# A change to a kernel

A Trainium2 kernel in raw Bass. Each change is traced through the code before it is run; then its result is given, and at the end why.

## The inputs

From the reference program:

~~~python
kernel_name = 'mk_metaformer_d2_conv_nchw512_r4_7f288f'
~~~

The reference program's inputs, by name, type and shape:

~~~text
x: float32 [8, 128, 16, 16]
L0_conv_w_qkv: float32 [384, 128, 1, 1]
L0_conv_w_dw: float32 [384, 1, 5, 5]
L0_conv_w_pw: float32 [384, 8, 1, 1]
L0_conv_w_proj: float32 [128, 256, 1, 1]
L0_conv_bn_gamma: float32 [128]
L0_conv_bn_beta: float32 [128]
L0_conv_bn_mean: float32 [128]
L0_conv_bn_var: float32 [128]
L0_ffn_gate_w: float32 [8, 128]
L0_ffn_w1: float32 [8, 128, 512]
L0_ffn_b1: float32 [8, 512]
L0_ffn_w2: float32 [8, 512, 128]
L0_ffn_b2: float32 [8, 128]
L1_conv_wq: float32 [128, 128]
L1_conv_bq: float32 [128]
L1_conv_wk: float32 [128, 128]
L1_conv_bk: float32 [128]
L1_conv_wv: float32 [128, 128]
L1_conv_bv: float32 [128]
L1_conv_wo: float32 [128, 128]
L1_conv_bo: float32 [128]
L1_ffn_router_w: float32 [16, 128]
L1_ffn_gate_w: float32 [16, 128, 256]
L1_ffn_up_w: float32 [16, 128, 256]
L1_ffn_down_w: float32 [16, 256, 128]
~~~

## The kernel

This version passes the check below. Parts that the changes do not touch are left out, as marked.

~~~python
from contextlib import ExitStack
import concourse.bass as bass
from concourse import mybir
F32 = mybir.dt.float32
F16 = mybir.dt.float16
I32 = mybir.dt.int32
ALU = mybir.AluOpType
ACT = mybir.ActivationFunctionType
AX = mybir.AxisListType
C = 128
B, HW = 8, 16
S = HW * HW
T = B * S
CH = 512
NCH = T // CH
TT = T // 128
# ... lines 17 to 20 left out
NG = 3 * C // G8
GT = C // G8
NH = C // HD
# ... lines 24 to 33 left out
E1, F1 = 16, 256
# ... lines 35 to 40 left out
NB = 2 * T // 128
def item_count(experts):
    return NB + experts - 1
NI0, NI1 = item_count(E0), item_count(E1)
def turned_by(n):
    return min(NB, 1 + 3 * n // 2)
ATT_SCALE = float(C) ** -0.5
V_BANKS = (6, 7, 2, 3)
P_BANKS = (3, 6)
MASKED = -1e30
def metaformer(nc, x, w_qkv, w_dw, w_pw, w_proj, bn_gamma, bn_beta, bn_mean, bn_var,
               gate_w, w1, b1, w2, b2, wq, bq, wk, bk, wv, bv, wo, bo,
               router_w, gate_ws, up_ws, down_ws, out):
    x_v = x.rearrange("b c h w -> c b (h w)")
    out_v = out.rearrange("b c h w -> c b (h w)")
    tok_dram = [nc.dram_tensor(f"tok{r}", (T, C), F32, kind="Internal").ap() for r in range(2)]
    y_dram = [nc.dram_tensor(f"y{r}", (2 * T, C), F32, kind="Internal").ap() for r in range(2)]
    ctx = ExitStack()
    with ctx:
        def sb(name, shape, dt=F32, own=ctx):
            return own.enter_context(nc.sbuf_tensor(name, shape, dt))
        def sem(name):
            return ctx.enter_context(nc.semaphore(name))
        bank = [ctx.enter_context(nc.psum_tensor(f"bank{i}", [128, CH], F32)) for i in range(8)]
        ident = sb("ident", [128, 128])
        center = sb("center", [128, 128])
        mean_w = sb("mean_w", [128, 1])
        ones = sb("ones", [128, 128])
# ... lines 69 to 74 stand in the diff
        item_id = sb("item_id", [128, NI1])
        passed = sb("passed", [128, NI1, E1 - 1])
        blk16 = sb("blk16", [128, 128])
        rank = sb("rank", [128, E1])
        eps = sb("eps", [128, 3])
        act_scratch = sb("act_scratch", [128, 1])
        (W_Q, W_K, W_V, W_P0, W_P1, W_AQ, W_AK, W_AV, W_AO, W_SM) = range(10)
        wT = sb("wT", [128, 10, 128])
        SM = {n: i for i, n in enumerate(
            ["gamma", "beta", "mean", "var", "bq", "bk", "bv", "bo"])}
        ROUT0, ROUT1 = 8, 8 + E0
        B1ROW = ROUT1 + E1
        SMROWS = B1ROW + E0 * M0
        bn = sb("bn", [128, 4])
        def vec(name):
            return wT[:, W_SM, SM[name]:SM[name] + 1]
        xs = sb("xs", [128, T])
        wide = sb("wide", [128, 2 * T])
        xn, xc = wide[:, 0:T], wide[:, T:2 * T]
        y_acc = wide
        ln_sq = sb("ln_sq", [128, T])
        ln_r = sb("ln_r", [128, 2, TT])
        ln_diag = sb("ln_diag", [128, 2, 4, 128])
        tok_ss = sb("tok_ss", [128, TT])
        tok_std = sb("tok_std", [128, TT])
        tok_lg = sb("tok_lg", [128, TT, E1])
        tok_inv = sb("tok_inv", [128, TT])
# ... lines 102 to 107 stand in the diff
        item = sb("item", [128, 5, NI1])
# ... lines 109 to 116 stand in the diff
        token = [sb(f"token{r}", [128, NB], I32) for r in range(2)]
        items = [sb(f"items{r}", [1, 2, NI1 + 1], I32) for r in range(2)]
        place_of = sb("place_of", [128, NB], I32)
        conv_ctx = ExitStack()
        cmap = sb("cmap", [128, 3, GT, HW * B], F32, conv_ctx)
        cw = sb("cw", [128, CWR, GU, KS, 128], F32, conv_ctx)
        conv_out = sb("conv_out", [128, 2, GU, HW * B], F32, conv_ctx)
        dw_band = sb("dw_band", [128, KS, NG, HW], F32, conv_ctx)
        pw_in = sb("pw_in", [128, G8, NG], F32, conv_ctx)
        heads_raw = [sb(f"heads{t}", [128, HW, HW, B], F32, conv_ctx) for t in range(3)]
        q_relu = sb("q_relu", [128, HW, HW, B], F32, conv_ctx)
        heads_agg = [heads_raw[0]] + [t[:, :].rearrange("p (x y b) -> p x y b", x=HW, y=HW) for t in (xn, ln_sq)]
        kvT = sb("kvT", [128, 2, 4, 132], F32, conv_ctx)
        kvm = sb("kvm", [128, B, 128 + NH], F32, conv_ctx)
        den = sb("den", [128, 2, 2, 2, NH], F32, conv_ctx)
        att_rows = sb("att_rows", [128, 2, 2, 128], F32, conv_ctx)
        wraw = sb("wraw", [128, 10, 128], F32, conv_ctx)
        dw_raw = sb("dw_raw", [NG, G8, KS, KS], F32, conv_ctx)
        pw_raw = sb("pw_raw", [NG, G8, G8], F32, conv_ctx)
# ... lines 136 to 143 left out
        sq_q = sb("sq_q", [128, T], F32, mid_ctx)
        sq_k = sb("sq_k", [128, T], F32, mid_ctx)
# ... lines 146 to 153 left out
        w_down0 = sb("w_down0", [128, E0 * M0 * C], F32, moe_ctx)
        b2_all = sb("b2_all", [128, E0 * C], F32, moe_ctx)
        hot_ctx = ExitStack()
        place_hot = sb("place_hot", [128, 128, 2 * TT], F16, hot_ctx)
        block_val = sb("block_val", [128, NB, 2 * TT], F16, hot_ctx)
        block_hot = sb("block_hot", [128, NB, 2 * TT], F16, hot_ctx)
        hot_ctx.close()
        x_cols = sb("x_cols", [128, NB * 128], F32, moe_ctx)
        x_rows = sb("x_rows", [128, RING, C], F32, moe_ctx)
        y_part = sb("y_part", [128, 2, C], F32, moe_ctx)
# ... lines 164 to 166 left out
        w_up1 = sb("w_up1", [128, E1 * 2 * F1], F32, moe_ctx)
        w_down1 = sb("w_down1", [128, E1 * 2 * C], F32, moe_ctx)
# ... lines 169 to 181 left out
        tables = sem("tables")
# ... lines 183 to 194 left out
        rt_chain, rt_diff, rt_exp = sem("rt_chain"), sem("rt_diff"), sem("rt_exp")
        router_mm, router_out = sem("router_mm"), sem("router_out")
        tok_logits, tok_sqd = sem("tok_logits"), sem("tok_sqd")
        tok_root, tok_scale = sem("tok_root"), sem("tok_scale")
        rt_mask, rt_prefix, rt_place, rt_value = sem("rt_mask"), sem("rt_prefix"), sem("rt_place"), sem("rt_value")
        rt_weights, rt_totals, rt_tiles_in = sem("rt_weights"), sem("rt_totals"), sem("rt_tiles_in")
        acc_zero = sem("acc_zero")
        rt_inverse, rt_table = sem("rt_inverse"), sem("rt_table")
        rows_mm, rows_copied = sem("rows_mm"), sem("rows_copied")
# ... lines 204 to 236 left out
        def build_weights(engine, u, i):
# ... lines 238 to 242 left out
            engine.tensor_tensor(
                cw[:, u % CWR, i, :, :].rearrange("p k (o x) -> p k o x", x=HW),
                pw_in[:, :, g].unsqueeze(1).unsqueeze(3).broadcast_to([128, KS, G8, HW]),
                dw_band[:, :, g, :].unsqueeze(2).broadcast_to([128, KS, G8, HW]),
                ALU.mult).then_inc(cw_built[i % 2], 1)
        IN_BOUNDS = "experts are counts of E - 1 comparisons, and a block is an item's number less its expert, kept in range"
# ... lines 249 to 251 left out
        def engine_values(which, table, most):
            return nc.values_load_multi_w_load_instructions(
                table, engines=(which,), min_val=0, max_val=most,
                skip_runtime_bounds_check_because=IN_BOUNDS)[1]
        ROW_BANKS = ((4, 5, 6, 7, 2, 3), (4, 5, 6, 2, 7, 3))
        def row_tile(r, i):
            n = C + (E0, E1)[r]
            return bank[ROW_BANKS[r][i // 3]][:, (i % 3) * n:(i % 3 + 1) * n]
        ROW_GROUPS = [range(3 * g, min(3 * g + 3, TT)) for g in range(6)]
# ... lines 261 to 263 left out
        def _(sp):
# ... lines 265 to 267 left out
            def rows_store(r):
                for c in range(NCH):
                    sp.wait_ge(rows_copied, TT * r + 4 * c + 4)
                    sp.dma_start(tok_dram[r][c * CH:(c + 1) * CH, :].rearrange("(t p) c -> p t c", p=128),
                                 chunk(ln_sq, c).rearrange("p (t c) -> p t c", c=C)).then_inc(rows_out[r], 16)
            def y_load(r):
                sp.wait_ge(moe[r].scattered, 16 * NB)
                for c in range(NCH):
                    for k, dst in enumerate((xc, ln_sq)):
                        sp.dma_start(chunk(dst, c).rearrange("p (t c) -> p t c", c=C),
                                     y_dram[r][k * T + c * CH:k * T + (c + 1) * CH, :]
# ... lines 279 to 283 left out
            for i, v in enumerate((bn_gamma, bn_beta, bn_mean, bn_var, bq, bk, bv, bo)):
                sp.dma_start(wraw[i:i + 1, W_SM, :], v.rearrange("(a n) -> a n", a=1)).then_inc(w_in, 16)
            sp.dma_start(wraw[ROUT0:ROUT0 + E0, W_SM, :], gate_w).then_inc(w_in, 16)
            sp.dma_start(wraw[ROUT1:ROUT1 + E1, W_SM, :], router_w).then_inc(w_in, 16)
# ... lines 288 to 312 left out
            sp.dma_start(w_down0[:, :].rearrange("p (e h) -> p e h", h=C), w2.rearrange("e (k p) h -> p (e k) h", p=128))\
                .then_inc(moe_w[0], 16)
            sp.wait_ge(x1_ready, NCH)
            sp.dma_start(b2_all[:, :], b2.rearrange("(a e) f -> a (e f)", a=1).broadcast_to([128, E0 * C]))\
                .then_inc(moe_w[0], 16)
            rows_store(0)
            w_up1_v = w_up1[:, :].rearrange("p (e g f) -> p e g f", e=E1, g=2)
            w_down1_v = w_down1[:, :].rearrange("p (e k h) -> p e k h", e=E1, k=2)
            for i in range(W1_LOADS):
                es = slice(i * E1 // W1_LOADS, (i + 1) * E1 // W1_LOADS)
# ... lines 323 to 337 left out
        def _(pool):
            pool.memset(ident[:, :], 0.0).then_inc(norm_consts, 1)
            pool.memset(center[:, :], -1.0 / C).then_inc(norm_consts, 1)
            pool.memset(mean_w[:, :], 1.0 / C).then_inc(norm_consts, 1)
            pool.memset(ones[:, :], 1.0).then_inc(norm_consts, 1)
            for i, v in enumerate((LN_C_EPS, LN_T_EPS, BN_EPS)):
# ... lines 344 to 347 left out
            pool.affine_select(out=center[:, :], in_=center[:, :], compare_op=ALU.not_equal, fill=1.0 - 1.0 / C,
# ... lines 349 to 359 left out
            pool.affine_select(out=band[0:G8 * KS, :, :, :], in_=band[0:G8 * KS, :, :, :], compare_op=ALU.is_ge, fill=0.0,
# ... lines 361 to 363 left out
            pool.affine_select(out=band[0:G8 * KS, :, :, :], in_=band[0:G8 * KS, :, :, :], compare_op=ALU.is_ge, fill=0.0,
                               base=KS - 1 - EDGE, pattern=[[1, HW], [0, G8], [-1, HW]], channel_multiplier=0)\
                .then_inc(consts, 1)
            pool.memset(blk16[:, :], 1.0).then_inc(att_consts, 1)
            pool.wait_ge(att_consts, 1)
            v = blk16[:, :].rearrange("p (g i) -> p g i", i=HD)
            pool.affine_select(out=v, in_=v, compare_op=ALU.is_ge, fill=0.0, base=0,
                               pattern=[[-HD, 128 // HD], [0, HD]], channel_multiplier=1).then_inc(att_consts, 1)
            pool.wait_ge(att_consts, 2)
            pool.affine_select(out=v, in_=v, compare_op=ALU.is_ge, fill=0.0, base=HD - 1,
                               pattern=[[HD, 128 // HD], [0, HD]], channel_multiplier=-1).then_inc(att_consts, 1)
            pool.memset(kvT[:, :, :, 128:129], 1.0).then_inc(kv_ones, 1)
            for e in range(E1):
                pool.memset(rank[:, e:e + 1], float(E1 - e)).then_inc(tables, 1)
            pool.memset(before[:, :], 1.0).then_inc(tables, 1)
            pool.wait_ge(tables, E1 + 1)
            pool.affine_select(out=before[:, :], in_=before[:, :], compare_op=ALU.is_gt, fill=0.0, base=0,
                               pattern=[[1, 128]], channel_multiplier=-1).then_inc(tables, 1)
            def table(out, pattern, base, step):
# ... lines 383 to 388 stand in the diff
            table(item_id[:, :], [[1, NI1]], 0, 0)
# ... lines 390 to 396 stand in the diff
                               base=TT, pattern=[[-128, 2], [TT, E1]], channel_multiplier=-1).then_inc(tables, 1)
            pool.wait_ge(band_out, 9)
            for u in range(len(UNITS)):
                for i in (0, 2):
                    build_weights(pool, u, i)
            def moe_pool(r, E):
                m = moe[r]
# ... lines 404 to 410 stand in the diff
                    pool.indirect_dma_start(
# ... lines 412 to 418 stand in the diff
                        out=y_dram[r], in_=y_acc[:, s * C:(s + 1) * C], in_offset=None,
                        out_offset=bass.IndirectOffsetOnAxis(ap=dest[r][:, s:s + 1], axis=0))\
                        .then_inc(m.scattered, 16)
            moe_pool(0, E0)
            moe_pool(1, E1)
        @block.scalar
        def _(act):
            def tile_rows(w):
                return w.rearrange("(h t d) k -> t h d k", t=3, d=HD)
            qkv_rows = tile_rows(w_qkv.rearrange("o i h w -> o (i h w)"))
            for t in ORDER:
                act.dma_start(wraw[:, W_Q + t, :], qkv_rows[t]).then_inc(qkv_in, 16)
            def load_table(func):
                act.activation(act_scratch[:, :], eps[:, 0:1], func)
            def ln_roots(n, e, between=None):
                load_table(ACT.Sqrt)
                for c in range(NCH):
                    act.wait_ge(ln_cent, NCH * n + c + 1)
# ... lines 437 to 444 left out
            def turn_dw():
                act.wait_ge(qkv_in, 16 * 5)
                act.activation(dw_row[:, :, :, :].rearrange("g k i c -> g i k c"), dw_raw[:, :, :, :], ACT.Copy)\
                    .then_inc(dw_rows_in, 1)
            ln_roots(0, 0, turn_dw)
            def heads(n, t):
                for c in range(NCH):
                    act.wait_ge(qkv_mm, NCH * n + c + 1)
                    src = bank[c][:, :].rearrange("p (b y x) -> p b y x", b=2, y=HW)
                    def to(m):
                        return m[:, :, :, 2 * c:2 * c + 2].rearrange("p x y b -> p b y x")
                    if t == 0:
                        act.activation(to(q_relu), src, ACT.Relu).then_inc(q_relued, 1)
                    act.activation(to(heads_raw[t]), src, ACT.Copy).then_inc(head_a, 1)
            heads(0, ORDER[0])
            for k in range(9):
                act.wait_ge(band_mm, k + 1)
                if k < 8:
                    act.activation(dw_band[:, :, :, 2 * k:2 * k + 2].rearrange("p k g x -> p x (k g)"),
                                   bank[4 + k % 4][:, 0:2 * KS * NG].rearrange("p (x n) -> p x n", x=2),
                                   ACT.Copy).then_inc(band_out, 1)
                else:
                    act.activation(pw_in[:, :, :].rearrange("p o g -> p (o g)"), bank[4][:, 0:G8 * NG],
                                   ACT.Copy).then_inc(band_out, 1)
# ... lines 469 to 472 left out
            def kv_copy(h, b):
# ... lines 474 to 479 left out
                src = bank[2 + i % 2][:, :].rearrange("p (j q) -> p j q", j=4)
                act.activation(kvT[:, i % 2, 0:2, 0:128], src[:, 0:2, :], ACT.Relu)
                act.activation(kvT[:, i % 2, 2:4, 0:128], src[:, 2:4, :], ACT.Copy).then_inc(kv_copied, 1)
            def att_copy(h, b):
                i = h * B + b
                act.wait_ge(att_turned, i + 1)
                act.activation(att[h][:, b * S:(b + 1) * S].rearrange("p (y x) -> p x y", x=HW),
                               bank[4 + (i + 1) % 2][:, S:2 * S].rearrange("p (x y) -> p x y", x=HW),
                               ACT.Copy).then_inc(att_out, 1)
            for s in range(GU * len(UNITS)):
# ... lines 490 to 496 left out
                if u == LAST:
# ... lines 498 to 501 left out
                    act.activation(conv_out[:, LAST % 2, i, :], bank[(LAST + i) % 2][:, i * 128:(i + 1) * 128],
                                   ACT.Relu if UNITS[LAST][0] == 0 else ACT.Copy).then_inc(conv_copied, 1)
# ... lines 504 to 506 left out
                elif s % GU == GU - 1:
                    act.wait_ge(conv_mm, u + 1)
                    if u >= 2:
                        act.wait_ge(conv_sent[u % 2], 16 * GU * (u // 2))
                    act.activation(conv_out[:, u % 2, :, :], bank[u % 2][:, :].rearrange("p (g n) -> p g n", g=GU),
                                   ACT.Relu if UNITS[u][0] == 0 else ACT.Copy).then_inc(conv_copied, 1)
                    act.wait_ge(conv_copied, u + 1)
                    for i in (0, 2):
                        conv_send(act, u, i)
            for b in range(B):
                att_copy(1, b)
            def token_scales(r):
                E = (E0, E1)[r]
                load_table(ACT.Sqrt)
                def squares(tiles):
                    for i in tiles:
                        act.activation(ln_sq[:, i * 128:(i + 1) * 128], row_tile(r, i)[:, 0:C], ACT.Square,
                                       accum_out=tok_ss[:, i:i + 1]).then_inc(tok_sqd, 1)
                def roots(h):
                    act.wait_ge(tok_sqd, TT * r + 8 * h + 8)
                    act.activation(tok_std[:, 8 * h:8 * h + 8], tok_ss[:, 8 * h:8 * h + 8], ACT.Sqrt,
# ... lines 528 to 556 stand in the diff
                        if n % LOADS == 0:
                            es = item_load(act, mybir.EngineType.Activation, r, EXPERT, n, NI, E - 1)
                        e = es[n % LOADS]
                        if n >= 3:
                            act.wait_ge(m.up, n - 2)
                        act.activation(w_block[:, n % 3, :], w_up0[:, bass.ds(e * F0, F0)], ACT.Copy).then_inc(m.w, 1)
                    for k in range(turned_by(n - 1) if n else 0, turned_by(n)):
                        act.wait_ge(m.turned, k + 1)
                        act.activation(x_cols[:, k * 128:(k + 1) * 128], bank[k % 2][:, 0:128], ACT.Copy)\
                            .then_inc(m.x_copied, 1)
                    if n >= 1:
                        j = n - 1
                        if r == 0:
                            act.wait_ge(m.h_in, j + 1)
                            if j >= 2:
                                act.wait_ge(m.down, j - 1)
                            act.activation(h_cols[:, j % 2, :], h_in[:, j % 2, :], ACT.Gelu_apprx_tanh)\
                                .then_inc(m.act, 1)
                        else:
# ... lines 576 to 580 left out
            def weigh_first(r):
                act.wait_ge(rt_weights, r + 1)
                for i in range(TT):
                    if i % 4 == 0:
                        act.wait_ge(y_in[i // 4], 32 * (r + 1))
                    act.activation(xc[:, i * 128:(i + 1) * 128], xc[:, i * 128:(i + 1) * 128], ACT.Copy,
# ... lines 587 to 594 left out
            for c in range(NCH):
                for j, (dst, b) in enumerate(((sq_q, "bq"), (sq_k, "bk"))):
# ... lines 597 to 599 left out
            for i in range(B + 2):
                if i < B:
                    st = sq_st[:, i % 3, :, :]
                    act.wait_ge(sq_max, i + 1)
                    act.activation(st[:, 1, :], st[:, 0, :], ACT.Copy, scale=-ATT_SCALE).then_inc(sq_nmax, 1)
# ... lines 605 to 611 left out
                if i >= 2:
# ... lines 613 to 616 left out
                    act.activation(sq_pT[:, k % 2, :, :],
                                   bank[P_BANKS[k % 2]][:, :].rearrange("p (m n) -> p m n", m=2),
                                   ACT.Copy).then_inc(sq_copied, 1)
# ... lines 620 to 622 left out
            moe_act(1, E1, NI1)
            weigh_first(1)
        @block.vector
        def _(dve):
            def ln_scale(n, between=None):
# ... lines 628 to 630 left out
                for c in range(NCH + 1):
                    if c == 2 and between:
                        between()
                    if c < NCH:
# ... lines 635 to 637 left out
                        dve.reciprocal(inv, std).then_inc(ln_inv, 1)
# ... lines 639 to 641 left out
                        dve.tensor_tensor(ln_diag[:, c % 2, :, :],
                                          ident[:, :].unsqueeze(1).broadcast_to([128, 4, 128]),
                                          inv.unsqueeze(2).broadcast_to([128, 4, 128]), ALU.mult)\
                            .then_inc(ln_inv, 1)
                    if c >= 1:
                        g = NCH * n + c - 1
                        dve.wait_ge(ln_spread, g + 1)
                        dve.tensor_tensor(chunk(xn, c - 1), chunk(xc, c - 1), bank[3 + c][:, :], ALU.mult)\
# ... lines 650 to 667 left out
            def mask(h, b):
# ... lines 669 to 673 left out
                dve.tensor_tensor(kvm[:, b, 0:128], kv[:, 0:128], blk16[:, :], ALU.mult)
                dve.tensor_scalar(kvm[:, b, 128:128 + NH], blk16[:, 0:128:HD], kv[:, 128:129], None,
                                  ALU.mult).then_inc(kv_masked, 1)
            def divide(h, b):
# ... lines 678 to 681 left out
                dve.tensor_scalar(d0, nd[:, :, 128:128 + NH], DIV_EPS, None, ALU.add).then_inc(den_step, 1)
                dve.wait_ge(den_step, 2 * i + 1)
                dve.reciprocal(d1, d0).then_inc(den_step, 1)
# ... lines 685 to 687 left out
                dve.tensor_tensor(att_rows[:, i % 2, :, :].rearrange("p j (h d) -> p j h d", d=HD),
                                  nd[:, :, 0:128].rearrange("p j (h d) -> p j h d", d=HD),
                                  d1.unsqueeze(3).broadcast_to([128, 2, NH, HD]), ALU.mult)\
# ... lines 691 to 696 left out
            for s in range(GU * len(UNITS)):
                if s == 2:
                    dve.wait_ge(router_mm, 1)
                    dve.tensor_copy(tok_w[:, 0, C:C + E0], bank[7][:, 0:E0])
                    dve.tensor_copy(tok_w[:, 1, C:C + E1], bank[7][:, E0:E0 + E1]).then_inc(router_out, 1)
                    for i in range(2):
                        dve.tensor_copy(tok_w[:, i, 0:C], center[:, :]).then_inc(router_out, 1)
# ... lines 704 to 712 left out
            dve.reciprocal(bn[:, 1:2], bn[:, 0:1]).then_inc(bn_step, 1)
            dve.wait_ge(bn_step, 2)
            dve.tensor_tensor(bn[:, 2:3], vec("gamma"), bn[:, 1:2], ALU.mult).then_inc(bn_step, 1)
            dve.wait_ge(bn_step, 3)
            dve.tensor_tensor(bn[:, 3:4], vec("mean"), bn[:, 2:3], ALU.mult).then_inc(bn_step, 1)
            dve.wait_ge(bn_step, 4)
            dve.tensor_tensor(bn[:, 3:4], vec("beta"), bn[:, 3:4], ALU.subtract).then_inc(bn_step, 1)
            dve.wait_ge(bn_step, 5)
            dve.tensor_scalar(xs[:, :], xs[:, :], bn[:, 3:4], None, ALU.add).then_inc(bn_step, 1)
            for n in range(B + 4):
                if n >= 5 and n % 2 == 1:
                    c = (n - 5) // 2
                    dve.wait_ge(proj_mm, c + 1)
                    if c == 0:
                        dve.wait_ge(bn_step, 6)
                    dve.scalar_tensor_tensor(out=chunk(xs, c), in0=bank[c][:, :], scalar=bn[:, 2:3],
                                             in1=chunk(xs, c), op0=ALU.mult, op1=ALU.add).then_inc(x1_ready, 1)
                if n < B:
                    divide(1, n)
            n_rt = [0]
            def step(ins):
# ... lines 734 to 785 stand in the diff
                for k in range(2):
# ... lines 787 to 796 stand in the diff
                end_at = ends[:, 0:E - 1].unsqueeze(1).broadcast_to([128, NI, E - 1])
                step(dve.tensor_tensor(gone, end_at, passed[:, 0:NI, 0:E - 1], ALU.is_lt))
                step(dve.tensor_reduce(e_f, gone, AX.X, ALU.add))
                dve.tensor_copy(items[r][:, EXPERT, 0:NI], item[0:1, 0, 0:NI]).then_inc(rt_table, 1)
# ... lines 801 to 811 stand in the diff
                e_f, b_f, first, count, mask = (item[:, i, 0:NI] for i in range(5))
                end_at = ends[:, 0:E - 1].unsqueeze(1).broadcast_to([128, NI, E - 1])
                step(dve.tensor_scalar(first, b_f, 128.0, col_id[:, :], ALU.mult, ALU.add))
                step(dve.tensor_tensor(gone, end_at, first.unsqueeze(2).broadcast_to([128, NI, E - 1]), ALU.is_le))
                step(dve.tensor_reduce(count, gone, AX.X, ALU.add))
                step(dve.tensor_tensor(mask, count, e_f, ALU.is_equal))
            def pair_weights(r):
                ex, sm = rv[:, 3, :], rv[:, 5, :]
                dve.wait_ge(rt_exp, r + 1)
                step(dve.tensor_scalar(sm, ex, 1.0, None, ALU.add))
                step(dve.reciprocal(pair_w[:, 0, :], sm))
                dve.tensor_tensor(pair_w[:, 1, :], ex, pair_w[:, 0, :], ALU.mult).then_inc(rt_weights, 1)
            def moe_vector(r, E, NI, w_up):
                m = moe[r]
                UP = (F0, 2 * F1)[r]
                dve.wait_ge(moe_w[r], 16 * (3, 3 * W1_LOADS)[r])
                e, at = {}, {}
                dve.wait_ge(rt_table, 4 * (r + 1))
                dve.wait_ge(acc_zero, r + 1)
                for n in range(NI + 3):
                    if n == 2:
                        item_masks(r, E)
                    if n == 5:
                        pair_weights(r)
                    if n < NI:
                        j = n
                        if j % LOADS == 0:
                            for i, v in enumerate(item_load(dve, mybir.EngineType.DVE, r, EXPERT, j, NI, E - 1)):
# ... lines 840 to 844 left out
                    if 0 <= n - 1 < NI:
                        j = n - 1
                        if r == 0:
# ... lines 848 to 850 left out
                            dve.tensor_tensor(h_in[:, j % 2, :].rearrange("p (k s) -> p k s", k=M0),
                                              bank[2 + j % 2][:, :].rearrange("p (k s) -> p k s", k=M0),
                                              wT[:, W_SM, bass.ds(e[j] * M0 + B1ROW, M0)].unsqueeze(2)
                                              .broadcast_to([128, M0, 128]), ALU.add).then_inc(m.h_in, 1)
                        else:
# ... lines 856 to 858 left out
                            dve.tensor_tensor(h_cols[:, j % 2, 0:F1], h_in[:, j % 2, 0:F1],
                                              bank[2 + j % 2][:, F1:2 * F1], ALU.mult).then_inc(m.h_in, 1)
                    if n >= 3:
                        j = n - 3
                        if j % LOADS == 0:
                            for i, v in enumerate(item_load(dve, mybir.EngineType.DVE, r, BLOCK, j, NI, (NB - 1) * C)):
# ... lines 865 to 867 left out
                        acc = y_acc[:, bass.ds(at.pop(j), C)]
# ... lines 869 to 871 left out
                        if r == 0:
                            part = y_part[:, j % 2, :]
                            dve.tensor_tensor(part, bank[6 + j % 2][:, 0:C], b2_all[:, bass.ds(ej * C, C)], ALU.add)\
                                .then_inc(m.part, 1)
                            dve.wait_ge(m.part, j + 1)
                        else:
                            part = bank[6 + j % 2][:, 0:C]
                        dve.scalar_tensor_tensor(out=acc, in0=part, scalar=mask, in1=acc, op0=ALU.mult, op1=ALU.add)\
                            .then_inc(m.y, 1)
            def moe_sum(r):
                dve.wait_ge(rt_weights, r + 1)
                for c in range(NCH + 1):
                    for i in range(4 * c, min(4 * c + 4, TT)):
                        rows = slice(i * 128, (i + 1) * 128)
                        dve.wait_ge(y_weighed, TT * r + i + 1)
                        dve.scalar_tensor_tensor(out=xc[:, rows], in0=ln_sq[:, rows], scalar=pair_w[:, 1, i:i + 1],
                                                 in1=xc[:, rows], op0=ALU.mult, op1=ALU.add).then_inc(y_added, 1)
                    if c >= 1:
                        dve.wait_ge(y_turned, NCH * r + c)
                        dve.tensor_tensor(chunk(xs, c - 1), chunk(xs, c - 1), bank[c - 1][:, :], ALU.add)\
# ... lines 892 to 900 left out
            for i in range(B + 6):
                if i < B:
                    dve.wait_ge(sq_s, i + 1)
                    dve.tensor_reduce(sq_st[:, i % 3, 0, :], bank[i % 3][:, :].rearrange("p (j m) -> p j m", j=2),
                                      AX.X, ALU.max).then_inc(sq_max, 1)
                if 1 <= i <= B:
# ... lines 907 to 909 left out
                    dve.reciprocal(st[:, 3, :], st[:, 2, :]).then_inc(sq_inv, 1)
# ... lines 911 to 913 left out
                    for j in range(2):
                        dve.tensor_scalar(sq_pn[:, k % 2, j, :], sq_p[:, k % 3, j, :],
                                          st[:, 3, j:j + 1], None, ALU.mult).then_inc(sq_norm, 1)
                if 3 <= i < B + 3:
                    k = i - 3
                    dve.wait_ge(sq_mm, k + 1)
                    dve.tensor_scalar(sq_o[:, k, :], bank[4 + k % 2][:, 0:S], vec("bv"), None, ALU.add)\
                        .then_inc(sq_out, 1)
                if i >= 7 and i % 2 == 1:
                    c = (i - 7) // 2
                    dve.wait_ge(wo_mm, c + 1)
                    dve.scalar_tensor_tensor(out=chunk(xs, c), in0=bank[7][:, :], scalar=vec("bo"),
                                             in1=chunk(xs, c), op0=ALU.add, op1=ALU.add).then_inc(x3_ready, 1)
            router(1, E1)
            moe_vector(1, E1, NI1, w_up1)
            moe_sum(1)
        @block.tensor
        def _(pe):
            pe.wait_ge(norm_consts, 9)
            def keep_clock(b, n):
                for _ in range(n):
                    pe.matmul(bank[b][:, :], ident[:, :], ones[:, :].unsqueeze(1).broadcast_to([128, 4, 128]),
                              start=True, stop=True)
            def layer_norm(n, ready, before=None, between=None, after=None):
                for c in range(NCH + 1):
                    if before and c < NCH:
                        before(c)
# ... lines 941 to 945 left out
                for s in range(NCH + LAG + 1):
# ... lines 947 to 955 left out
                    if c == 0:
                        keep_clock(7, 1)
# ... lines 958 to 1054 left out
            pe.matmul(bank[7][:, 0:E0 + E1], center[:, :], wT[:, W_SM, ROUT0:ROUT0 + E0 + E1], start=True, stop=True)\
                .then_inc(router_mm, 1)
            pe.wait_ge(router_out, 1)
            for s in range(GU * len(UNITS)):
                if s in STEPS:
# ... lines 1060 to 1063 left out
                    for lag, stage in enumerate(stages[0:4 if h == 0 else 2]):
# ... lines 1065 to 1098 left out
                    pe.wait_ge(att_out, B + 2 * c + 2)
                    if c == 3:
                        pe.wait_ge(att_div, 2 * B - 2)
                        pe.matmul(bank[c][:, :], wT[:, W_P0, :], chunk(att[0], c), start=True, stop=False)
                    pe.matmul(bank[c][:, :], wT[:, W_P1, :], chunk(att[1], c), start=False, stop=True)\
                        .then_inc(proj_mm, 1)
            def token_norm(r, ready, E):
                pe.wait_ge(router_out, 3)
                for g, tiles in enumerate(ROW_GROUPS):
                    for i in tiles:
                        if i % 4 == 0:
                            pe.wait_ge(*ready(i // 4))
                        mm = pe.matmul(row_tile(r, i), xs[:, i * 128:(i + 1) * 128], tok_w[:, r, 0:C + E],
                                       start=True, stop=True)
                    mm.then_inc(rows_mm, 1)
                keep_clock(0, 2)
                slots(r, E)
            def slots(r, E):
                nh = TT * E // 128
                pe.wait_ge(rt_mask, r + 1)
                for h in range(nh):
                    mm = pe.matmul(bank[0][:, h * 128:(h + 1) * 128],
                                   chosen[:, 8 * h:8 * h + 8, :].rearrange("p e t -> p (e t)"), ones16[:, :],
                                   start=True, stop=True)
                mm.then_inc(rt_totals, 1)
                pe.matmul(bank[1][:, 0:TT * E], before[:, :], chosen[:, 0:E, :].rearrange("p e t -> p (e t)"),
                          start=True, stop=False)
                pe.wait_ge(rt_tiles_in, r + 1)
                for g in range(nh):
                    for h in range(g + 1):
                        pe.matmul(bank[1][:, g * 128:(g + 1) * 128], tiles_in[:, h, :],
                                  (before if g == h else ones16)[:, :], start=False, stop=(h == nh - 1))
                for h in range(nh):
                    mm = pe.matmul(bank[1][:, 256:256 + E], tiles_in[:, h, :], end_cols[:, h, 0:E],
                                   start=(h == 0), stop=(h == nh - 1))
                mm.then_inc(rt_prefix, 1)
                pe.wait_ge(rt_value, r + 1)
                for i in range(2 * TT):
                    if i % TT == 0:
                        pe.wait_ge(rt_place, 2 * r + i // TT + 1)
# ... lines 1139 to 1145 stand in the diff
                UP = (F0, 2 * F1)[r]
                pe.wait_ge(rt_table, 4 * (r + 1))
                pe.wait_ge(moe_w[r], 16 * (3, 3 * W1_LOADS)[r])
                pe.wait_ge(rows_copied, TT * (r + 1))
                e, at = {}, {}
                for n in range(NI + 3):
                    if 0 <= n - 1 < NI:
                        j = n - 1
                        if j % LOADS == 0:
                            for i, v in enumerate(item_load(pe, mybir.EngineType.PE, r, BLOCK, j, NI, (NB - 1) * 128)):
                                at[j + i] = v
                        pe.wait_ge(m.w, j + 1)
                        pe.wait_ge(m.x_copied, min(j + 1, NB))
                        if j >= 2:
                            pe.wait_ge(m.h_in, j - 1)
                        for i in range(UP // 128):
                            mm = pe.matmul(bank[2 + j % 2][:, i * 128:(i + 1) * 128],
                                           w_block[:, j % 3, i * 128:(i + 1) * 128],
                                           x_cols[:, bass.ds(at[j], 128)],
# ... lines 1165 to 1172 left out
                    if n >= 3:
                        j = n - 3
                        if j % LOADS == 0:
                            for i, v in enumerate(item_load(pe, mybir.EngineType.PE, r, EXPERT, j, NI, E - 1)):
# ... lines 1177 to 1181 left out
                        for i in range(K):
                            mm = pe.matmul(bank[6 + j % 2][:, 0:C], h_cols[:, j % 2, i * 128:(i + 1) * 128],
                                           w_down[:, bass.ds(ej * (K * C) + i * C, C)],
                                           start=(i == 0), stop=(i == K - 1))
                        mm.then_inc(m.down, 1)
            def y_columns(r):
                def turn(c):
                    if c == 0 and r == 0:
                        pe.wait_ge(y_in[0], 32)
                        keep_clock(7, 2)
# ... lines 1192 to 1205 left out
            layer_norm(1, lambda c: (x_moe, c + 1), before=y_columns(0), after=queries_keys)
# ... lines 1207 to 1258 left out
            token_norm(1, lambda c: (x3_ready, c + 1), E1)
            moe_tensor(1, E1, NI1, w_down1)
# ... lines 1261 to 1267 left out
def kernel(**inputs):
# ... lines 1269 to 1278 left out
    args.append(nc.dram_tensor("out_dram", (B, C, HW, HW), F32, kind="ExternalOutput").ap())
# ... lines 1280 to 1282 left out
~~~

## The check

Each version is built for the chip and then run in the instruction-level simulator with its race detector on. The run must end, and the outputs must be finite and agree with the reference within bounds. A version can fail by a data race, a semaphore race, a deadlock, NaN or inf, wrong values, a read of memory that it has not written, or a refusal by the build. The simulator fills memory that was never written with NaN and refuses most reads of bytes that still belong to an earlier tile.

## Change 1, to the kernel above

~~~diff
--- before.py
+++ after.py
@@ -69,6 +69,8 @@
         before = sb("before", [128, 128], F16)
         ones16 = sb("ones16", [128, 128], F16)
         place_id = sb("place_id", [128, 128, 2 * TT], F16)
+        block_id = sb("block_id", [128, NB, 2 * TT], F16)
+        low_high = sb("low_high", [128, 2, 2 * TT], I32)
         pair_id = sb("pair_id", [128, 2, TT], F16)
         tok_w = sb("tok_w", [128, 2, C + E1])
         end_cols = sb("end_cols", [128, 2, E1], F16)
@@ -102,15 +104,15 @@
         att = [xc, ln_sq]
         rt = [sb(f"rt{i}", [128, TT, E1]) for i in range(3)]
         hots = sb("hots", [128, 2, TT, E1])
-        chosen = sb("chosen", [128, E1, TT], F16)
+        chosen = sb("chosen", [128, TT, E1], F16)
         tiles_in = sb("tiles_in", [128, 2, 128], F16)
         ends = sb("ends", [128, E1])
         item = sb("item", [128, 5, NI1])
         beyond = sb("beyond", [128, NI1, E1 - 1])
         col_id = sb("col_id", [128, 1])
         rv = sb("rv", [128, 8, TT])
-        slot_f = sb("slot_f", [128, 2, TT])
-        slot_i = sb("slot_i", [128, 3, 2, TT], I32)
+        slot_i = sb("slot_i", [128, 2 * TT], I32)
+        slot_parts = sb("slot_parts", [128, 2, 2 * TT], I32)
         place = sb("place", [128, 2, 2, TT], F16)
         pair_w = sb("pair_w", [128, 2, TT])
         dest = [sb(f"dest{r}", [128, NB], I32) for r in range(2)]
@@ -383,6 +385,9 @@
                 pool.iota(out, pattern, base=base, channel_multiplier=step,
                           allow_small_or_imprecise_dtypes=True).then_inc(tables, 1)
             table(place_id[:, :, :], [[1, 128], [0, 2 * TT]], 0, 0)
+            table(block_id[:, :, :], [[128, NB], [0, 2 * TT]], 0, 0)
+            table(low_high[:, 0, :], [[0, 2 * TT]], 127, 0)
+            table(low_high[:, 1, :], [[0, 2 * TT]], (NB - 1) * 128, 0)
             table(pair_id[:, 0, :], [[128, TT]], 0, 1)
             table(pair_id[:, 1, :], [[128, TT]], -T, 1)
             table(col_id[:, :], [[0, 1]], 0, 1)
@@ -390,7 +395,7 @@
             table(passed[:, :, :], [[128, NI1], [-128, E1 - 1]], 0, 0)
             pool.memset(ones16[:, :], 1.0).then_inc(tables, 1)
             pool.memset(end_cols[:, :, :], 1.0).then_inc(tables, 1)
-            pool.wait_ge(tables, E1 + 10)
+            pool.wait_ge(tables, E1 + 13)
             pool.affine_select(out=passed[:, :, :], in_=passed[:, :, :], compare_op=ALU.is_ge, fill=1e6,
                                base=NB - 1, pattern=[[-1, NI1], [1, E1 - 1]], channel_multiplier=0).then_inc(tables, 1)
             pool.affine_select(out=end_cols[:, :, :], in_=end_cols[:, :, :], compare_op=ALU.is_gt, fill=0.0,
@@ -404,7 +409,7 @@
                 pool.wait_ge((x1_ready, x3_ready)[r], NCH)
                 pool.memset(y_acc[:, :], 0.0).then_inc(acc_zero, 1)
                 pool.wait_ge(rows_out[r], 16 * NCH)
-                pool.wait_ge(rt_table, 4 * r + 3)
+                pool.wait_ge(rt_table, 4 * r + 1)
                 for j in range(NB):
                     if j >= RING:
                         pool.wait_ge(m.turned, j - RING + 1)
@@ -412,7 +417,7 @@
                         out=x_rows[:, j % RING, :], out_offset=None, in_=tok_dram[r],
                         in_offset=bass.IndirectOffsetOnAxis(ap=token[r][:, j:j + 1], axis=0))\
                         .then_inc(m.gathered[j % RING], 16)
-                pool.wait_ge(rt_table, 4 * r + 4)
+                pool.wait_ge(rt_table, 4 * r + 2)
                 for s in range(NB):
                     pool.wait_ge(m.y, s + E)
                     pool.indirect_dma_start(
@@ -528,29 +533,24 @@
                                    scale=1.0 / C, bias=eps[:, 1:2]).then_inc(tok_root, 1)
                 for g, tiles in enumerate(ROW_GROUPS):
                     act.wait_ge(rows_mm, 6 * r + g + 1)
-                    a, n = tiles[0], len(tiles)
-                    src = bank[ROW_BANKS[r][g]][:, 0:n * (C + E)].rearrange("p (t q) -> p t q", t=n)
-                    act.activation(tok_lg[:, a:a + n, 0:E], src[:, :, C:C + E], ACT.Copy).then_inc(tok_logits, 1)
-                    if g < 4:
-                        squares(tiles)
+                    squares(tiles)
                     if g == 3:
                         roots(0)
-                squares(range(12, TT))
                 roots(1)
             def router_exp(r):
                 act.wait_ge(rt_diff, r + 1)
                 act.activation(rv[:, 3, :], rv[:, 2, :], ACT.Exp).then_inc(rt_exp, 1)
             def token_rows(r):
                 for i in range(TT):
-                    if i % 8 == 0:
-                        act.wait_ge(tok_scale, 2 * r + i // 8 + 1)
+                    if i == 0:
+                        act.wait_ge(tok_scale, r + 1)
                     act.activation(ln_sq[:, i * 128:(i + 1) * 128], row_tile(r, i)[:, 0:C], ACT.Copy,
                                    scale=tok_inv[:, i:i + 1]).then_inc(rows_copied, 1)
             def moe_act(r, E, NI):
                 m = moe[r]
                 if r == 0:
                     act.wait_ge(moe_w[0], 48)
-                    act.wait_ge(rt_table, 1)
+                    act.wait_ge(rt_table, 3)
                 load_table((ACT.Gelu_apprx_tanh, ACT.Silu)[r])
                 for n in range(NI + 1):
                     if r == 0 and n < NI:
@@ -734,52 +734,57 @@
                 n_rt[0] += 1
                 ins.then_inc(rt_chain, 1)
                 dve.wait_ge(rt_chain, n_rt[0])
-            def token_inverse(r, h):
-                dve.wait_ge(tok_root, 2 * r + h + 1)
-                dve.reciprocal(tok_inv[:, 8 * h:8 * h + 8], tok_std[:, 8 * h:8 * h + 8]).then_inc(tok_scale, 1)
+            def token_inverse(r):
+                dve.wait_ge(tok_root, 2 * r + 2)
+                dve.reciprocal(tok_inv[:, :], tok_std[:, :]).then_inc(tok_scale, 1)
             def router(r, E):
                 l2, eq, sc = (t[:, :, 0:E] for t in rt)
                 oh1, oh2 = (hots[:, k, :, 0:E] for k in range(2))
                 lg = tok_lg[:, :, 0:E]
-                m1, m2, d = (rv[:, i, :] for i in range(3))
+                m1, d = rv[:, 0, :], rv[:, 2, :]
                 mx = rv[:, 4, :]
                 def per_e(v):
                     return v.unsqueeze(2).broadcast_to([128, TT, E])
                 rk = rank[:, 0:E].unsqueeze(1).broadcast_to([128, TT, E])
+                for g, tiles in enumerate(ROW_GROUPS):
+                    a, n = tiles[0], len(tiles)
+                    dve.wait_ge(rows_mm, 6 * r + g + 1)
+                    src = bank[ROW_BANKS[r][g]][:, 0:n * (C + E)].rearrange("p (t q) -> p t q", t=n)
+                    dve.tensor_copy(tok_lg[:, a:a + n, 0:E], src[:, :, C:C + E]).then_inc(tok_logits, 1)
                 dve.wait_ge(tok_logits, 6 * (r + 1))
                 if r == 0:
-                    dve.wait_ge(tables, 12 + E1)
-                for src, top, oh in ((lg, m1, oh1), (l2, m2, oh2)):
-                    step(dve.tensor_reduce(top, src, AX.X, ALU.max))
-                    step(dve.tensor_tensor(eq, src, per_e(top), ALU.is_equal))
-                    step(dve.tensor_tensor(sc, eq, rk, ALU.mult))
+                    dve.wait_ge(tables, 15 + E1)
+                step(dve.tensor_reduce(m1, lg, AX.X, ALU.max))
+                step(dve.tensor_tensor(eq, lg, per_e(m1), ALU.subtract))
+                for oh in (oh1, oh2):
+                    if oh is oh2:
+                        step(dve.scalar_tensor_tensor(out=l2, in0=oh1, scalar=MASKED, in1=eq,
+                                                      op0=ALU.mult, op1=ALU.add))
+                        step(dve.tensor_reduce(d, l2, AX.X, ALU.max))
+                        step(dve.tensor_tensor(l2, l2, per_e(d), ALU.subtract))
+                    step(dve.scalar_tensor_tensor(out=sc, in0=(eq if oh is oh1 else l2), scalar=0.0, in1=rk,
+                                                  op0=ALU.is_ge, op1=ALU.mult))
                     step(dve.tensor_reduce(mx, sc, AX.X, ALU.max))
                     step(dve.tensor_tensor(oh, sc, per_e(mx), ALU.is_equal))
-                    if oh is oh1:
-                        step(dve.scalar_tensor_tensor(out=l2, in0=oh1, scalar=MASKED, in1=lg,
-                                                      op0=ALU.mult, op1=ALU.add))
-                dve.tensor_tensor(chosen[:, 0:E, :].rearrange("p e t -> p t e"), oh1, oh2, ALU.add).then_inc(rt_mask, 1)
-                step(dve.tensor_tensor(d, m2, m1, ALU.subtract))
+                dve.tensor_tensor(chosen[:, :, 0:E], oh1, oh2, ALU.add).then_inc(rt_mask, 1)
+                token_inverse(r)
+                dve.wait_ge(tok_scale, r + 1)
+                dve.tensor_tensor(d, d, tok_inv[:, :], ALU.mult).then_inc(rt_diff, 1)
                 nh = TT * E // 128
                 dve.wait_ge(rt_totals, r + 1)
                 dve.tensor_copy(tiles_in[:, 0:nh, :], bank[0][:, 0:nh * 128].rearrange("p (h q) -> p h q", h=nh))\
                     .then_inc(rt_tiles_in, 1)
-                token_inverse(r, 0)
                 dve.wait_ge(rt_prefix, r + 1)
-                step(dve.tensor_copy(ends[:, 0:E], bank[1][:, 256:256 + E]))
                 slot = bank[1][:, 0:TT * E].rearrange("p (e t) -> p t e", e=E)
-                for k, oh in enumerate((oh1, oh2)):
-                    dve.tensor_tensor(oh, oh, slot, ALU.mult).then_inc(rt_chain, 1)
-                    n_rt[0] += 1
-                dve.wait_ge(rt_chain, n_rt[0])
-                step(dve.tensor_reduce(slot_f[:, :, :], hots[:, :, :, 0:E], AX.X, ALU.add))
-                step(dve.tensor_copy(slot_i[:, 0, :, :], slot_f[:, :, :]))
-                step(dve.tensor_scalar(slot_i[:, 1, :, :], slot_i[:, 0, :, :], 127, None, ALU.bitwise_and))
-                step(dve.tensor_scalar(slot_i[:, 2, :, :], slot_i[:, 0, :, :], 7, None, ALU.arith_shift_right))
-                step(dve.tensor_copy(place[:, :, :, :], slot_i[:, 1:3, :, :]))
+                both = hots[:, :, :, 0:E]
+                step(dve.tensor_tensor(both, both, slot.unsqueeze(1).broadcast_to([128, 2, TT, E]), ALU.mult))
+                step(dve.tensor_reduce(slot_i[:, :], both.rearrange("p k t e -> p (k t) e"), AX.X, ALU.max))
+                step(dve.tensor_tensor(slot_parts[:, :, :], slot_i[:, :].unsqueeze(1).broadcast_to([128, 2, 2 * TT]),
+                                       low_high[:, :, :], ALU.bitwise_and))
+                step(dve.tensor_copy(place[:, :, :, :].rearrange("p h k t -> p h (k t)"), slot_parts[:, :, :]))
                 def pairs(t, n):
                     return t.rearrange("p k t -> p (k t)").unsqueeze(1).broadcast_to([128, n, 2 * TT])
-                step(dve.tensor_tensor(block_hot[:, 0:NB, :], place_id[:, 0:NB, :], pairs(place[:, 1, :, :], NB),
+                step(dve.tensor_tensor(block_hot[:, 0:NB, :], block_id[:, :, :], pairs(place[:, 1, :, :], NB),
                                        ALU.is_equal))
                 dve.tensor_tensor(block_val[:, 0:NB, :], block_hot[:, 0:NB, :], pairs(pair_id[:, :, :], NB),
                                   ALU.mult).then_inc(rt_value, 1)
@@ -787,10 +792,12 @@
                     dve.tensor_tensor(place_hot[:, :, k * TT:(k + 1) * TT], place_id[:, :, k * TT:(k + 1) * TT],
                                       place[:, 0, k, :].unsqueeze(1).broadcast_to([128, 128, TT]),
                                       ALU.is_equal).then_inc(rt_place, 1)
-                    if k == 0:
-                        token_inverse(r, 1)
-                dve.wait_ge(tok_scale, 2 * (r + 1))
-                dve.tensor_tensor(d, d, tok_inv[:, :], ALU.mult).then_inc(rt_diff, 1)
+                step(dve.tensor_copy(ends[:, 0:E], bank[1][:, 256:256 + E]))
+                dve.wait_ge(rt_inverse, r + 1)
+                s = bank[0][:, 0:NB]
+                step(dve.tensor_copy(place_of[:, :], s))
+                dve.tensor_scalar(token[r][:, :], place_of[:, :], T - 1, None, ALU.bitwise_and).then_inc(rt_table, 1)
+                dve.tensor_scalar(dest[r][:, :], place_of[:, :], 2 * T - 1, None, ALU.bitwise_and).then_inc(rt_table, 1)
                 NI = item_count(E)
                 gone = beyond[:, 0:NI, 0:E - 1]
                 e_f, b_f, first, count, mask = (item[:, i, 0:NI] for i in range(5))
@@ -801,11 +808,6 @@
                 step(dve.tensor_tensor(b_f, item_id[:, 0:NI], e_f, ALU.subtract))
                 dve.tensor_scalar(items[r][:, BLOCK, 0:NI], item[0:1, 1, 0:NI], float(NB - 1), 128.0, ALU.min, ALU.mult)\
                     .then_inc(rt_table, 1)
-                dve.wait_ge(rt_inverse, r + 1)
-                s = bank[0][:, 0:NB]
-                step(dve.tensor_copy(place_of[:, :], s))
-                dve.tensor_scalar(token[r][:, :], place_of[:, :], T - 1, None, ALU.bitwise_and).then_inc(rt_table, 1)
-                dve.tensor_scalar(dest[r][:, :], place_of[:, :], 2 * T - 1, None, ALU.bitwise_and).then_inc(rt_table, 1)
             def item_masks(r, E):
                 NI = item_count(E)
                 gone = beyond[:, 0:NI, 0:E - 1]
@@ -1118,10 +1120,10 @@
                 pe.wait_ge(rt_mask, r + 1)
                 for h in range(nh):
                     mm = pe.matmul(bank[0][:, h * 128:(h + 1) * 128],
-                                   chosen[:, 8 * h:8 * h + 8, :].rearrange("p e t -> p (e t)"), ones16[:, :],
+                                   chosen[:, :, 8 * h:8 * h + 8].rearrange("p t e -> p e t"), ones16[:, :],
                                    start=True, stop=True)
                 mm.then_inc(rt_totals, 1)
-                pe.matmul(bank[1][:, 0:TT * E], before[:, :], chosen[:, 0:E, :].rearrange("p e t -> p (e t)"),
+                pe.matmul(bank[1][:, 0:TT * E], before[:, :], chosen[:, :, 0:E].rearrange("p t e -> p e t"),
                           start=True, stop=False)
                 pe.wait_ge(rt_tiles_in, r + 1)
                 for g in range(nh):
@@ -1139,7 +1141,8 @@
                     mm = pe.matmul(bank[0][:, 0:NB], place_hot[:, :, i], block_val[:, 0:NB, i],
                                    start=(i == 0), stop=(i == 2 * TT - 1))
                 mm.then_inc(rt_inverse, 1)
-                keep_clock(1, 2)
+                pe.wait_ge(rows_copied, TT * (r + 1))
+                keep_clock(4, 2)
             def moe_tensor(r, E, NI, w_down):
                 m = moe[r]
                 K = (M0, 2)[r]
~~~

### Trace

1. The hunks in order.
 - Adds `block_id` (F16 [128,NB,2*TT]) and `low_high` (I32 [128,2,2*TT]).
 - `chosen` becomes [128,TT,E1]; `slot_f` goes; `slot_i` becomes [128,2*TT]; `slot_parts` is new.
 - Three more `table` calls; the pool wait goes from E1+10 to E1+13.
 - Pool waits on `rt_table` become 4r+1 (token) and 4r+2 (dest).
 - ACT no longer copies logits, and `squares` runs for each group; `tok_scale` is counted once per router; `moe_act` waits for `rt_table` 3.
 - DVE copies logits, does new top-two arithmetic, an early `rt_diff`, a new slot split, and a late `ends`; token and dest come before the item tables.
 - PE reads `chosen` transposed, waits for `rows_copied`, and runs `keep_clock(4, 2)`.

2. Counts on `tables`. There are E1 for rank, one memset of `before` and one select, giving E1+2. Then place_id, block_id, two low_high, two pair_id, col_id, item_id, passed, ones16 and end_cols add 11, giving E1+13. Two selects make E1+15. DVE waits for `15 + E1` before `rk`, `block_id` or `low_high` is read, so these names are written first.

3. Values. T=2048, TT=16, NB=32. `block_id` holds 0, 128, ..., 3968, and 3968 = 31*128 is exact in F16. The masks are 127 and 3968 = 0xF80. Slot 300 gives 44 and 256, and block_id[2] = 256 matches. Slot 4095 gives 127 and 3968. `before` is 1 where column exceeds partition, so slots start at 0 and are never negative. `ALU.max` over one-hot times slot therefore returns the slot, 0 included. The k and t dims of `hots` merge (strides 256 and 16) for E < E1 too. The result goes from fp32 to I32 exactly, being below 2^24, and max accumulates nothing.

4. Top two. `eq = lg - m1` is 0 at the maximum and negative elsewhere; `is_ge 0` times rank, then max and equality, picks the first expert. `l2 = oh1*MASKED + eq`, and its maximum is d = m2 - m1; subtracting d in place gives 0 at the second. Each is wrapped in `step`, which waits on `rt_chain`. Subtraction can merge values only within one rounding. `d*tok_inv` equals the old difference times the inverse. `rv[:, 1, :]` is no longer written; no printed line reads it.

5. ACT counts. `squares(tiles)` runs over groups of 3,3,3,3,3,1, which is 16 increments. `roots(0)` waits for 16r+8 after 12 tiles were issued; `roots(1)` waits for 16r+16 after all. DVE `token_inverse` waits for `tok_root` 2r+2, then increments `tok_scale` to r+1; ACT `token_rows` waits for r+1 at i=0. DVE logits need only `rows_mm`. Could ACT hang in `router_exp` if it stands before `token_rows`? `rt_diff` needs only `tok_root` and earlier DVE steps, so either order ends.

6. Does the logits copy race with ACT? For group g both wait for `rows_mm` 6r+g+1. DVE reads columns C:C+E of each tile and ACT reads 0:C of the same bank, with no order between them. No byte is shared and neither writes. The Trainium skill's PSUM page says that on silicon ScalarE and VectorE reads of one bank and quadrant collide even at disjoint columns. This is a real hardware hazard. Whether the simulator's detector counts two reads is not decided by any printed line; a detector of unordered accesses normally needs a write. It stays open as the main risk.

7. PE writes into those banks. The DVE logits reads finish before `rt_mask` (wait on `tok_logits` 6(r+1)), and PE waits for `rt_mask` in `slots`. ACT's row reads end with `rows_copied` 16(r+1), which PE now awaits before `keep_clock(4, 2)` overwrites bank 4. ACT's rows need `tok_scale`, which DVE gives before waiting for `rt_totals`. There is no cycle.

8. Late `ends`. It reads bank 1 columns 256:256+E after `rt_place`. Which PE write to bank 1 could come first? `keep_clock` now uses bank 4. The next is the turning of x rows, which needs a gather, which needs pool's `rt_table` 4r+1, incremented by the token write after `step(... ends ...)`. The inverse matmuls meanwhile use bank 0. `place_of` reads bank 0 before that same token increment. Both reads are closed.

9. `rt_table` order is now token 1, dest 2, EXPERT 3, BLOCK 4. Pool reads token at 4r+1 and dest at 4r+2; ACT loads experts only for r=0 and waits for 3; DVE and PE wait for 4(r+1). All increments come from DVE, whose queue is strict FIFO according to the PSUM page of the Trainium skill. A total of 4 per router is kept.

10. `chosen`. DVE writes [t,e]; PE reads `p t e -> p e t`, so output row e*16+t is kept, as is the column order for bank 1. For E0 only columns 0:E are used, all written. The stationary operand becomes two free dims of 8 by 16, F16, 128 weights. The moving operand in `keep_clock` already has two free dims against a flat output; for the stationary side `place_hot[:, :, i]` is strided but one-dimensional. The Trainium skill does not state a refusal of a two-dim stationary pattern, so a small build risk remains.

11. Aliases. place_hot, block_val and block_hot take 8192+2048+2048 = 12288 bytes under x_cols (16384). ACT writes x_cols after `m.turned`, which follows the inverse matmuls on PE; the earlier pool gathers write x_rows, beyond it. In-place `both` multiplication follows `rt_totals`, which follows `rt_mask`, so the `chosen` addition has read hots. Only one operand of it is PSUM.

12. Space: 2048+256 for the new tables, +256 for slot_parts, -128 for slot_f, and slot_i 384 to 128. Net +2176 bytes per partition; the total cannot be formed from the printed lines.

13. Weighing. Counts, values and bank reuse agree. The riskiest access is the unordered pair of reads in step 6, with the two-dim stationary operand and the space next. The riskiest moved read, `ends` in bank 1, is closed by `step` before the token increment together with pool's wait at `4 * r + 1`. The forecast is that the version passes, with a bank conflict as the likeliest failure.

Verdict before the run: it passes the check (chance of passing: 68 in 100).

### Result

The version was refused by the build.

~~~text
AssertionError: matmul: the stationary operand (lhsT) lowers to [[256, 128], [1, 8], [16, 16]], which must be a [K, M] pattern with exactly one free dimension (got 3 dims including the partition dim); slice or rearrange lhsT so its free dims merge (the compiler back end: "RHS AP can only have one free dimension")
  line 932, in metaformer: @block.tensor
  line 1201, in _: token_norm(0, lambda c: (x1_ready, c + 1), E0)
  line 1117, in token_norm: slots(r, E)
  line 1122, in slots: mm = pe.matmul(bank[0][:, h * 128:(h + 1) * 128],
~~~

## Trying a fix

Step 10 names this fault: the stationary operand's two free dims of 8 by 16. They are the message's [1, 8] and [16, 16]; [256, 128] is the partition dim. Merging them needs expert-major `chosen`, since `tiles_in` keeps row e*16+t and bank 1 keeps column e*16+t.

~~~diff
--- before.py
+++ after.py
@@ -105,5 +105,5 @@
         rt = [sb(f"rt{i}", [128, TT, E1]) for i in range(3)]
         hots = sb("hots", [128, 2, TT, E1])
-        chosen = sb("chosen", [128, TT, E1], F16)
+        chosen = sb("chosen", [128, E1, TT], F16)
         tiles_in = sb("tiles_in", [128, 2, 128], F16)
         ends = sb("ends", [128, E1])
@@ -767,5 +767,5 @@
                     step(dve.tensor_reduce(mx, sc, AX.X, ALU.max))
                     step(dve.tensor_tensor(oh, sc, per_e(mx), ALU.is_equal))
-                dve.tensor_tensor(chosen[:, :, 0:E], oh1, oh2, ALU.add).then_inc(rt_mask, 1)
+                dve.tensor_tensor(chosen[:, 0:E, :].rearrange("p e t -> p t e"), oh1, oh2, ALU.add).then_inc(rt_mask, 1)
                 token_inverse(r)
                 dve.wait_ge(tok_scale, r + 1)
@@ -1121,8 +1121,8 @@
                 for h in range(nh):
                     mm = pe.matmul(bank[0][:, h * 128:(h + 1) * 128],
-                                   chosen[:, :, 8 * h:8 * h + 8].rearrange("p t e -> p e t"), ones16[:, :],
+                                   chosen[:, 8 * h:8 * h + 8, :].rearrange("p e t -> p (e t)"), ones16[:, :],
                                    start=True, stop=True)
                 mm.then_inc(rt_totals, 1)
-                pe.matmul(bank[1][:, 0:TT * E], before[:, :], chosen[:, :, 0:E].rearrange("p t e -> p e t"),
+                pe.matmul(bank[1][:, 0:TT * E], before[:, :], chosen[:, 0:E, :].rearrange("p e t -> p (e t)"),
                           start=True, stop=False)
                 pe.wait_ge(rt_tiles_in, r + 1)
~~~

Eight rows of `chosen` are now 128 adjacent elements, so the stationary operand has one free dim; DVE again writes the transposed view. No count or byte total changes. The tensor body stands last in the listing, so the allocations and the vector body were likely already built. What the refusal may still hide is a fault of the run: unordered ACT and DVE reads of the row banks, or a tie in the new top-two arithmetic. Both seem unlikely. Chance of passing: 84 in 100.

The patched version failed with a data race.

~~~text
PsumBankConflict: PSUM bank conflict (core 0): Activation READ(bank4) and the earlier DVE READ(bank4) both use PSUM bank 4, partitions 0-31, and nothing orders them: the earlier instruction is DVE instruction #140 and engine Activation is only synchronized with DVE instructions through #137. Two engines may not access one 2048-byte PSUM bank within the same 32-partition quadrant at the same time, reads included and whether or not their bytes overlap (here partitions 0-127 on DVE and 0-127 on Activation): the bank is one single-ported RAM per partition and the hardware does not arbitrate. On trn2 the NEFF runs to completion and NRT reports TRAINIUM_NC_ERROR_TYPE_PSUM_COLLISION (NRT_EXEC_COMPLETED_WITH_ERR, code 1004), a colliding read can return corrupted data and a colliding Activation or DVE write is mostly dropped; measured for every pairing of a PE write, an Activation read or write and a DVE read or write in one block, clean across quadrants and across banks. Order the two with a semaphore wait, or put them on different banks. (neuron-cc's scheduler fences such pairs, in a pass c
~~~

### A second try, on top of the first

The first try cured the build fault, which hid this one, the pair of reads left open in step 6. The message, cut at its end, puts an Activation read and the earlier DVE instruction #140 in bank 4; Activation is synchronized with DVE only through #137. For group 0 of `ROW_GROUPS`, whose bank is 4, DVE copies columns C:C+E and ACT's `squares(tiles)` reads columns 0:C. Both wait only for `rows_mm`, so nothing orders them. The change set this off by moving the logits copy from ACT to `dve.tensor_copy(tok_lg[:, a:a + n, 0:E], ...)`. All six groups have the slip. ACT has to wait for the copy of its group: `tok_logits` already counts these, and one wait in the group loop also orders the later `token_rows` reads. Making DVE wait for `tok_sqd` would delay the logits instead.

~~~diff
--- before.py
+++ after.py
@@ -534,4 +534,5 @@
                 for g, tiles in enumerate(ROW_GROUPS):
                     act.wait_ge(rows_mm, 6 * r + g + 1)
+                    act.wait_ge(tok_logits, 6 * r + g + 1)
                     squares(tiles)
                     if g == 3:
~~~

DVE raises `tok_logits` six times per router, in group order, so 6r+g+1 means that group's read is done. The six copies wait only for `rows_mm`, and `tok_root` is awaited after them, so no cycle arises if DVE needs no later ACT work before the router, which is likely. Each group has its own bank, so no other pair remains there. No space changes. The remaining risk is a later race or wrong value that this stop hid. Chance of passing: 85 in 100.

The patched version passed the check.

The last run confirms both repairs: one free dimension for the stationary operand, and an ordered pair of reads. The patch cures both faults for the check; it was not run on a chip. It gives up the overlap of a group's logits copy with `squares`, and the change's t-major `chosen`. The `rows_mm` wait kept beside the new one adds no order, since DVE raises `tok_logits` after its own. The forecast that DVE needs no later ACT work was a guess at left-out lines.

## Why change 1 failed

By the rule that the build's message states, `lhsT` may have one free dimension. The two here, of 8 and 16, merge only where the outer step equals the inner step times the inner count. Before the change, `chosen` was stored with e outside t, where that product holds.

The second fault has another rule, stated by the check and by the PSUM page of the Trainium skill: two engines may not access one bank and quadrant at the same time, reads included, even at disjoint columns. Before the change ACT did both reads of each row bank, so its own queue kept them apart. Once DVE took the logits copy, a semaphore had to do that.

On a chip. The build refuses this version, so no program exists and nothing reaches a chip.

The trace in hindsight. Step 10 reached the right operand, even its two free dims, then rated it only "a small build risk". The printed code held a warning: the removed lines flattened `chosen` with `"p e t -> p (e t)"`, while the new `"p t e -> p e t"` leaves the dimensions apart. The step's two comparisons, a moving operand and a stationary one that it rightly called one-dimensional, gave no precedent for two free dimensions on the stationary side.

Step 13 then ranked a possible bank conflict above a build question that every schedule meets.

Step 6 found the two unordered readers of one bank and called them a real hardware hazard, yet left them open on the remark that a detector "normally needs a write". The second run shows that this check counts two reads. A hazard that the PSUM page names should have weighed against the forecast of a pass. The effect on silicon was not run.

To carry over. When a change alters the layout or the view of a buffer that a matmul takes as `lhsT`, write out the lowered steps and counts and check that outer step = inner step * inner count, so that exactly one free dimension remains. When it moves a PSUM read or write to another engine, order that access against every other engine's access to the same bank and quadrant.
